# A change to a kernel

A Trainium2 kernel in raw Bass. Each change is traced through the code before it is run; then its result is given, and at the end why.

## The inputs

From the reference program:

~~~python
kernel_name = 'mk_gnn_ffn_d1_gnn_r8_1947c7'
~~~

The reference program's inputs, by name, type and shape:

~~~text
x: float32 [2500, 512]
src: int32 [40000]
dst: int32 [40000]
L0_gnn_W_e: float32 [8, 512, 64]
L0_gnn_W_r: float32 [8, 512, 64]
L0_gnn_a: float32 [8, 320]
L0_ffn_Wg: float32 [512, 8]
L0_ffn_W1: float32 [8, 512, 256]
L0_ffn_b1: float32 [8, 256]
L0_ffn_W2: float32 [8, 256, 512]
L0_ffn_b2: float32 [8, 512]
~~~

## The kernel

This version passes the check below. Parts that the changes do not touch are left out, as marked.

~~~python
from contextlib import ExitStack
import concourse.bass as bass
from concourse import mybir
F32 = mybir.dt.float32
BF16 = mybir.dt.bfloat16
I32 = mybir.dt.int32
U32 = mybir.dt.uint32
ALU = mybir.AluOpType
ACT = mybir.ActivationFunctionType
AX_X = mybir.AxisListType.X
P = 128
N = 2500
F = 512
NB = -(-N // P)
TAIL = N - (NB - 1) * P
HEADS = 8
D = F // HEADS
CH = F // P
# ... lines 19 to 28 left out
LC = GT * P
TW = F + HEADS
# ... lines 31 to 36 left out
EXPERTS = 8
HID = 256
HCH = HID // P
# ... lines 40 to 46 stand in the diff
    shape = list(ap.shape)
    shape[axis] = n
    return ap.to_broadcast(shape)
# ... lines 50 to 52 left out
    def sb(self, name, shape, dt=F32):
        return self.ctx.enter_context(self.nc.sbuf_tensor(name, shape, dt))
    def ps(self, name, shape, dt=F32):
        return self.ctx.enter_context(self.nc.psum_tensor(name, shape, dt))
class Chain:
    def __init__(self, sem):
        self.sem, self.count = sem, 0
    def on(self, eng):
        def link(ins):
            self.mark(ins)
            eng.wait_ge(self.sem, self.count)
        return link
    def mark(self, ins):
        self.count += 1
        ins.then_inc(self.sem, 1)
# ... lines 68 to 74 left out
def project_and_sort(nc, k, sem, x, src, dst, we, wr, a, table_d, he_d):
    x_sb, hrs = k["x_sb"], k["hrs"]
    XB, SB, XT, AR = 6, 6, 4, 5
    with ExitStack() as ctx:
# ... lines 79 to 88 stand in the diff
        root = s.sb("root", [P, NB])
        rstd = s.sb("rstd", [P, NB])
        move = s.sb("move", [P, NB])
# ... lines 92 to 95 left out
        sq = s.sb("sq", [P, SB, HEADS, D])
        own = s.sb("own", [P, 2, HEADS])
        lin_sb = s.sb("lin_sb", [P, XB, 2 * HEADS])
        lin_src = s.sb("lin_src", [P, NB, HEADS])
        lin_rest = s.sb("lin_rest", [P, NB, HEADS])
# ... lines 101 to 113 left out
        shift = s.sb("shift", [P, P])
        window = s.sb("window", [P, 64], BF16)
        minus_bf = s.sb("minus_bf", [P, P], BF16)
# ... lines 117 to 123 stand in the diff
        part_b = key[0][:, :].bitcast(I32)[:, 0:Q]
        t_ps = s.ps("t_ps", [P, 2, F])
        r_ps = s.ps("r_ps", [P, 2, F])
# ... lines 127 to 136 stand in the diff
        less_hi, less_mid, row_ready = sem("hi_taken"), sem("mid_taken"), sem("row_ready")
        row_out = [sem(f"row_out{j}") for j in range(XB)]
# ... lines 139 to 142 left out
        with nc.Block() as block:
            @block.sync
            def _(sp):
                sp.dma_start(src_i[:, :], src.rearrange("(p t) -> p t", t=EC)).then_inc(loaded, 16)
                sp.dma_start(dst_i[:, :], dst.rearrange("(p t) -> p t", t=EC)).then_inc(loaded, 16)
                load_x = lambda c: sp.dma_start(x_sb[:, 4 * c:4 * c + 4, :],
                                                x[512 * c:512 * (c + 1), :].rearrange("(b p) f -> p b f", p=P)).then_inc(xin[c], 16)
                load_x(0)
                for c in range(CH):
                    sp.dma_start(w_r[:, c, :].rearrange("p (h d) -> p h d", h=HEADS),
                                 wr[:, c * P:(c + 1) * P, :].rearrange("h p d -> p h d")).then_inc(wrin, 16)
                for c in range(CH):
                    sp.dma_start(w_e[:, c, :].rearrange("p (h d) -> p h d", h=HEADS),
                                 we[:, c * P:(c + 1) * P, :].rearrange("h p d -> p h d")).then_inc(wein, 16)
# ... lines 157 to 159 left out
                sp.dma_start(x_sb[:, 16:NB - 1, :],
                             x[2048:(NB - 1) * P, :].rearrange("(b p) f -> p b f", p=P)).then_inc(xin[4], 16)
                sp.wait_ge(tail_clear, 1)
                sp.dma_start(x_sb[0:TAIL, NB - 1, :], x[(NB - 1) * P:N, :]).then_inc(xin[4], 16)
# ... lines 164 to 169 left out
            def _(pool):
# ... lines 171 to 177 left out
                link(pool.memset(k["ident"][:, :], 0.0))
                pool.affine_select(out=k["ident"][:, :], in_=k["ident"][:, :], compare_op=ALU.not_equal,
# ... lines 180 to 186 left out
                link(pool.tensor_scalar(minus_bf[:, :], k["ident"][:, :], -1.0, None, ALU.mult))
                pool.nop().then_inc(ident_made, 1)
                link(pool.tensor_copy(k["ident_bf"][:, :], k["ident"][:, :]))
                link(pool.memset(k["ones"][:, :], 1.0))
                link(pool.affine_select(out=k["before"][:, :], in_=k["ones"][:, :], compare_op=ALU.is_gt,
                                        fill=0.0, base=0, pattern=[[1, P]], channel_multiplier=-1))
# ... lines 193 to 198 stand in the diff
                                            compare_op=ALU.not_equal, fill=1.0, base=-t,
                                            pattern=[[0, CH], [-TG, STRIPS], [0, 2]], channel_multiplier=1))
                pool.nop().then_inc(ident_made, 1)
                for b in range(NB):
                    pool.wait_ge(row_ready, b // 2 + 1)
                    pool.dma_start(table_d[b * P:(b + 1) * P, :], row[:, b % XB, :]).then_inc(row_out[b % XB], 16)
                for j in range(XB):
# ... lines 206 to 213 stand in the diff
                    if t == 0:
                        act.wait_ge(loaded, 32)
# ... lines 216 to 218 left out
                def take_root(n):
                    act.wait_ge(rready, n + 1)
                    act.activation(root[:, STAT_PARTS[n]], var[:, STAT_PARTS[n]], ACT.Sqrt).then_inc(rdone, 1)
# ... lines 222 to 227 left out
                def turned(b):
# ... lines 229 to 231 left out
                    act.copy(xt[:, b % XT, :, :], t_ps[:, b % 2, :].rearrange("p (c n) -> p c n", c=CH)).then_inc(xt_ready, 1)
                def keep_rows(b):
# ... lines 234 to 237 left out
                    act.copy(row[:, b % XB, 0:F], r_ps[:, j, :])
                    if b >= SB:
                        act.wait_ge(row_ready, (b - SB) // 2 + 1)
                    act.activation(sq[:, b % SB, :, :].rearrange("p h d -> p (h d)"), r_ps[:, j, :], ACT.Square)
                    act.copy(hrs[:, b, 0, :], r_ps[:, j, :]).then_inc(hi_ready, 1)
                def keep_he(b):
# ... lines 244 to 247 left out
                    act.copy(he[:, j, :], e_ps[:, j, :]).then_inc(he_ready, 1)
                def keep_mid(b):
                    act.wait_ge(less_hi, b + 1)
                    act.copy(hrs[:, b, 1, :], r_ps[:, b % 2, :]).then_inc(mid_ready, 1)
                def keep_lo(b):
                    act.wait_ge(less_mid, b + 1)
                    act.copy(hrs[:, b, 2, :], r_ps[:, b % 2, :]).then_inc(lo_ready, 1)
# ... lines 255 to 260 stand in the diff
                for t in range(8, 14):
# ... lines 262 to 273 stand in the diff
                    if b + 1 < NB:
                        turned(b + 1)
# ... lines 276 to 286 left out
            def _(pe):
                def turn(b):
# ... lines 289 to 291 left out
                    for c in range(CH):
                        last = pe.transpose(t_ps[:, b % 2, c * P:(c + 1) * P], xn[:, b % 2, c * P:(c + 1) * P], k["ident"][:, :])
                    last.then_inc(tp, 1)
                def project_r(b):
# ... lines 296 to 298 left out
                    for c in range(CH):
                        if b == 0:
                            pe.wait_ge(wrin, 16 * CH)
                        last = pe.matmul(r_ps[:, b % 2, :], xt[:, b % XT, c, :], w_r[:, c, :], start=(c == 0), stop=(c == CH - 1))
                    last.then_inc(hr_done, 1)
                def project_e(b):
                    if b >= 2:
                        pe.wait_ge(he_ready, b - 1)
                    if b == 0:
                        pe.wait_ge(wein, 16 * CH)
                    for c in range(CH):
                        last = pe.matmul(e_ps[:, b % 2, :], xt[:, b % XT, c, :], w_e[:, c, :], start=(c == 0), stop=(c == CH - 1))
                    last.then_inc(he_done, 1)
                def project_lin(b):
                    pe.wait_ge(linr, 1)
                    if b >= 1:
                        pe.wait_ge(lin_ready, b)
                    for c in range(CH):
                        last = pe.matmul(l_ps[:, 0:2 * HEADS], xt[:, b % XT, c, :], lin[:, c, :], start=(c == 0), stop=(c == CH - 1))
                    last.then_inc(lin_done, 1)
                def take_hi(b):
                    pe.wait_ge(hi_ready, b + 1)
                    pe.matmul(r_ps[:, b % 2, :], minus_bf[:, :], hrs[:, b, 0, :], start=False, stop=False,
                              skip_group_check=True).then_inc(less_hi, 1)
                def take_mid(b):
                    pe.wait_ge(mid_ready, b + 1)
                    pe.matmul(r_ps[:, b % 2, :], minus_bf[:, :], hrs[:, b, 1, :], start=False, stop=True,
# ... lines 326 to 331 left out
                def turn_key(point):
                    for n, at_point in enumerate(KEY_TURNS):
                        if at_point == point:
                            pe.wait_ge(key_out, n + 1)
# ... lines 336 to 346 stand in the diff
                    project_r(b)
                    if b >= 1:
                        take_mid(b - 1)
                    turn_key(2 * b)
                    project_e(b)
                    take_hi(b)
                    if b >= 2:
                        project_lin(b - 2)
# ... lines 355 to 361 stand in the diff
            def _(dve):
                link = k["dve_chain"].on(dve)
                mark = k["dve_chain"].mark
                at = [0]
                def prepare(n, first):
                    cols = STAT_PARTS[n]
                    if first:
                        for b in range(cols.start, cols.stop):
                            if b % 4 == 0:
                                dve.wait_ge(xin[b // 4], 16 if b < 16 else 32)
# ... lines 372 to 376 left out
                        dve.tensor_scalar(var[:, cols], mv[:, cols, 1], EPS, None, ALU.add).then_inc(rready, 1)
                    else:
# ... lines 379 to 401 stand in the diff
                    mark(dve.tensor_tensor(lin_src[:, b:b + 2, :], terms[:, :, 0:HEADS], own[:, :, :], ALU.add))
                    dve.tensor_tensor(row[:, b % XB:b % XB + 2, F:TW], terms[:, :, HEADS:], own[:, :, :], ALU.add).then_inc(row_ready, 1)
                    dve.wait_ge(row_ready, i + 1)
                def exchange(h, mirror=False, out=None):
# ... lines 406 to 412 left out
                    mark(dve.tensor_tensor(pairs(out)[:, :, 0, :], low, to(high), ALU.min))
                    link(dve.tensor_tensor(pairs(out)[:, :, 1, :], high, to(low), ALU.max))
                def sort_inside(n):
                    exchange(1 << (n - 1), mirror=True)
                    for e in range(n - 2, -1, -1):
                        exchange(1 << e)
# ... lines 419 to 437 left out
                def come_back(n):
                    dve.nop().then_inc(key_out, 1)
                    dve.wait_ge(key_turned, n + 1)
                    link(dve.tensor_copy(key[at[0]][:, :], k_ps[:, :]))
                def make_signs():
                    dve.wait_ge(lines_made, 1)
                    for m in range(8):
                        mark(dve.tensor_scalar(bit_i[:, m:m + 1], line_i[:, m:m + 1], m, 1,
# ... lines 446 to 449 left out
                    mark(dve.tensor_copy(turn_sign[:, 0:1], sign[:, 0:1]))
                    link(dve.tensor_tensor(turn_sign[:, 1:8], sign[:, 0:7], sign[:, 1:8], ALU.mult))
                    pads = slice(96, P)
# ... lines 453 to 457 left out
                    link(dve.tensor_tensor(lo[pads, :], odd[pads, :], lo[pads, :], ALU.subtract))
                    link(dve.tensor_scalar(odd[pads, :], sign[pads, 0:1], -256.0, 256.0, ALU.mult, ALU.add))
                    link(dve.tensor_scalar(span[pads, :], span[pads, :], float(-TOP), None, ALU.add))
                def insert_pads():
                    pads = slice(96, P)
                    dve.wait_ge(tallied, NB)
                    link(dve.tensor_reduce(need[pads, :], k_ps[pads, 0:EC], AX_X, ALU.add))
# ... lines 465 to 477 left out
                sort_inside(1)
                sort_inside(2)
                prepare(0, True)
                sort_inside(3)
# ... lines 482 to 502 stand in the diff
                    for e in range(m - 1, -1, -1):
                        exchange(1 << e, out=turn_in if e == 0 else None)
# ... lines 505 to 513 stand in the diff
                                     k_ps[:, :].rearrange("e (c p) -> e p c", c=CH)[:, 0:G, :]))
                link(dve.tensor_scalar(part_b, whole_b, PAD, None, ALU.bitwise_and))
                link(dve.tensor_scalar(pad_b, part_b, float(PAD), None, ALU.is_equal))
                mark(dve.scalar_tensor_tensor(k["target"][:, :], pad_b, float(-PAD), part_b, ALU.mult, ALU.add))
                link(dve.tensor_scalar(k["tile_block_i"][:, :], whole_b, 19, None, ALU.logical_shift_right))
                link(dve.tensor_scalar(part_b, whole_b, 12, P - 1, ALU.logical_shift_right, ALU.bitwise_and))
                link(dve.scalar_tensor_tensor(k["local"][:, :], pad_b, float(P), part_b, ALU.mult, ALU.add))
                link(dve.tensor_copy(whole, turn_in[:, :]))
                link(dve.tensor_scalar(part, whole, PAD, None, ALU.bitwise_and))
                link(dve.tensor_scalar(is_pad, part, float(PAD), None, ALU.is_equal))
                link(dve.tensor_scalar(part, whole, 12, P - 1, ALU.logical_shift_right, ALU.bitwise_and))
                link(dve.scalar_tensor_tensor(k["local_rows"][:, :], is_pad, float(P), part, ALU.mult, ALU.add))
                link(dve.tensor_scalar(part, whole, 12, None, ALU.logical_shift_right))
# ... lines 527 to 534 stand in the diff
                link(dve.tensor_copy(k["lins"][:, :, 0, :], lin_src[:, :, :]))
                link(dve.tensor_tensor(lin_rest[:, :, :], lin_src[:, :, :], k["lins"][:, :, 0, :], ALU.subtract))
                link(dve.tensor_copy(k["lins"][:, :, 1, :], lin_rest[:, :, :]))
                link(dve.tensor_tensor(k["lins"][:, :, 2, :], lin_rest[:, :, :], k["lins"][:, :, 1, :], ALU.subtract))
def score_edges(nc, k, sem, a, table_d, local_d):
    RING = 4
    hrs, lins, att = k["hrs"], k["lins"], k["att"]
    with ExitStack() as ctx:
# ... lines 543 to 549 left out
        first = home[:, 0:LC]
# ... lines 551 to 554 left out
        lin_sum = s.sb("lin_sum", [P, GT, HEADS])
# ... lines 556 to 571 left out
        ain, wready = sem("score_a_in"), sem("score_weights")
# ... lines 573 to 575 left out
        lin_summed = sem("lin_summed")
# ... lines 577 to 584 left out
        with nc.Block() as block:
            @block.sync
            def _(sp):
                for half in range(2):
                    for n, piece in enumerate((3, 4)):
                        sp.dma_start(raw[half * D:(half + 1) * D, n, :],
                                     a.rearrange("(c t) f -> f c t", t=2)[piece * D:(piece + 1) * D, :, half],
                                     allow_slow_non_contiguous=True).then_inc(ain, 16)
                sp.dma_start(local_d[:, :], k["local_rows"][0:G, :]).then_inc(local_out, 16)
                sp.wait_ge(local_out, 16)
                for n, (tg, st) in enumerate(order):
                    if n >= RING:
                        sp.wait_ge(hots, n - RING + 1)
                    sp.dma_start(spread[:, n % RING, :], local_d[st * TG + tg, :].partition_broadcast(P)).then_inc(locs[n % RING], 16)
# ... lines 599 to 613 left out
            def _(dve):
                link = k["dve_chain"].on(dve)
                mark = k["dve_chain"].mark
                mark(dve.memset(heads[:, :], 0.0))
                mark(dve.memset(extra[:, :, :, :, :, :], 0.0))
                link(dve.memset(cin[:, :, :, :, :], 0.0))
                mark(dve.memset(heads[0:D, 30:31], 1.0))
                mark(dve.memset(heads[D:P, 31:32], 1.0))
                dve.wait_ge(ain, 64)
                link(dve.tensor_scalar(raw[:, 1, :], raw[:, 1, :], -0.5, None, ALU.mult))
                mark(dve.tensor_tensor(by_abs[:, :, :], bcast(heads[:, :], 1, CH), bcast(raw[:, 0, :], 2, 62), ALU.mult))
                link(dve.tensor_tensor(by_square[:, :, :], bcast(heads[:, :], 1, CH), bcast(raw[:, 1, :], 2, 62), ALU.mult))
                dve.nop().then_inc(wready, 1)
# ... lines 627 to 629 left out
                def subtract(n, t):
# ... lines 631 to 634 left out
                    dve.tensor_tensor(row, row, gs_ps[:, (GT * n + t) % 3, :], ALU.subtract).then_inc(dready, 1)
# ... lines 636 to 638 left out
                def add_lin(n):
# ... lines 640 to 642 left out
                    dve.tensor_reduce(lin_sum[:, :, :], lin_ps[:, n % 2, 0:GT * 3 * HEADS].rearrange("p (t i h) -> p t h i", t=GT, i=3),
                                      AX_X, ALU.add).then_inc(lin_summed, 1)
                    dve.wait_ge(lin_summed, n + 1)
# ... lines 646 to 653 left out
                def lead_penalties():
                    dve.wait_ge(penned, TG + 1)
                    mark(dve.memset(lead[:, 0:1], 0.0))
                    link(dve.tensor_tensor_scan(lead[:, 1:L], pen[:, 1:L], pen[:, 1:L], 0.0, ALU.min, ALU.min))
                    mark(dve.tensor_tensor(ends[:, 0:1], lead[:, L - 1:L], pen[:, 0:1], ALU.add))
                    mark(dve.tensor_tensor(ends[:, 2:3], lead[:, L - 1:L], pen[:, L:L + 1], ALU.add))
                def strip_scores(tg, step):
# ... lines 661 to 667 left out
                    if step == 2:
                        link(dve.tensor_tensor(first, al[:, lo:hi], lead[:, lo:hi], ALU.add))
                    if step == 3:
                        link(dve.tensor_reduce(fpart[:, tg:tg + 1], first, AX_X, ALU.max))
# ... lines 672 to 674 left out
                for n in range(G + 2):
                    if n < G:
                        subtract(n, 0)
                    if multiplies(n - 2):
                        times(n - 2, 3)
                    if n < G:
                        subtract(n, 1)
# ... lines 682 to 685 left out
                    if n < G:
                        subtract(n, 2)
                    if multiplies(n - 1):
                        times(n - 1, 1)
                    if n < G:
                        subtract(n, 3)
# ... lines 692 to 702 left out
                mark(dve.tensor_copy(ends[:, 1:2], fw[:, L - 1:L]))
                link(dve.tensor_reduce(ends[:, 3:4], fpart[:, :], AX_X, ALU.max))
                dve.nop().then_inc(ask, 1)
# ... lines 706 to 709 left out
                mark(dve.tensor_tensor_scan(flat(run, 0), flat(hm, 0), flat(hm, 1), -BIG, ALU.add, ALU.max))
                link(dve.tensor_tensor_scan(flat(run, 1)[:, ::-1], flat(hm, 2)[:, ::-1], flat(hm, 3)[:, ::-1], -BIG,
                                            ALU.add, ALU.max))
                mark(dve.tensor_copy(cin[:, 0, :, 1:16, :].rearrange("p c s h -> p c h s"), run[:, 0, :, :, 0:15]))
                link(dve.tensor_copy(cin[:, 1, :, 0:15, :].rearrange("p c s h -> p c h s"), run[:, 1, :, :, 1:16]))
                dve.nop().then_inc(ask, 1)
                dve.wait_ge(cols_down, 1)
                mark(dve.tensor_tensor(carry[:, 0:1], pen[:, 0:1], gs_ps[:, 0, 0:1], ALU.add))
                link(dve.tensor_tensor(carry[:, 1:2], pen[:, L:L + 1], gs_ps[:, 0, 1:2], ALU.add))
                for tg in range(TG - 1, -1, -1):
# ... lines 720 to 724 left out
                    dve.tensor_tensor(al[:, lo:hi], al[:, lo:hi], lead[:, lo:hi], ALU.subtract).then_inc(shift_done, 1)
            @block.tensor
            def _(pe):
# ... lines 728 to 735 left out
                def blocks_of(n):
                    tg, st = order[n]
                    q = (st * TG + tg) * GT
                    _, blocks = nc.values_load_multi_w_load_instructions(
                        k["tile_block_i"][0:1, q:q + GT], engines=[mybir.EngineType.PE], min_val=0, max_val=NB - 1,
                        skip_runtime_bounds_check_because="a tile's block is the upper part of a source node's number")
                    return blocks
                def fetch(n, t, blk):
# ... lines 744 to 747 left out
                    for piece in range(3):
                        pe.matmul(gs_ps[:, (GT * n + t) % 3, :], h, hrs[:, bass.ds(blk, 1), piece, :].rearrange("p a f -> p (a f)"),
                                  start=(piece == 0), stop=(piece == 2))
                    if t == 0 and n >= 2:
                        pe.wait_ge(extras, n - 1)
                    pe.matmul(lin_ps[:, n % 2, t * 3 * HEADS:(t + 1) * 3 * HEADS], h,
                              lins[:, bass.ds(blk, 1), :, :].rearrange("p a i f -> p (a i f)"),
                              start=True, stop=True).then_inc(gathered, 1)
                def turn(n, c):
# ... lines 757 to 759 left out
                    for t in range(GT):
                        last = pe.transpose(d_ps[:, c % 2, t * P:(t + 1) * P], gd[:, n % RING, t, c * P:(c + 1) * P],
                                            k["ident"][:, :])
                    last.then_inc(dturned, 1)
                def reduce(n):
# ... lines 765 to 767 left out
                    column = slice(30 - 2 * st, 62 - 2 * st)
# ... lines 769 to 782 left out
                    if st == STRIPS - 1:
                        pe.wait_ge(extras, n + 1)
                        for t in range(GT):
                            last = pe.matmul(sc_ps[:, t * P:(t + 1) * P],
                                             extra[:, tg % 2, t, :, :, :].rearrange("p c s h -> p (c s h)"), k["ident"][:, :],
# ... lines 788 to 800 left out
                for c in range(4):
                    last = pe.transpose(lin_row[0:1, c * P:(c + 1) * P], ends[:, c:c + 1], k["ident"][:, :])
                last.then_inc(rows_up, 1)
                pe.wait_ge(ask, 2)
                for c in range(2):
                    last = pe.transpose(gs_ps[:, 0, c:c + 1], cin[:, c, :, :, :].rearrange("p c s h -> p (c s h)"), k["ident"][0:1, 0:1])
                last.then_inc(cols_down, 1)
                for n in range(TG):
# ... lines 809 to 812 left out
                    for t in range(GT):
                        lo = tg * LC + t * P
                        last = pe.transpose(d_ps[:, n % 2, t * P:(t + 1) * P], fw[:, lo:lo + P], k["ident"][:, :])
                    last.then_inc(att_turned, 1)
            @block.scalar
            def _(act):
                act.wait_ge(wready, 1)
                def weigh(n, c):
                    j = n % 2
                    act.wait_ge(dturned, CH * n + c + 1)
                    if n >= 2:
                        act.wait_ge(red, n - 1)
                    act.activation(ab[:, j, c, :], d_ps[:, c % 2, :], ACT.Abs).then_inc(abr, 1)
                    if n in SQUARED:
                        act.activation(uv[:, j, c, :], d_ps[:, c % 2, :], ACT.Square).then_inc(ur, 1)
                    else:
                        act.wait_ge(abr, CH * n + c + 1)
                        act.activation(uv[:, j, c, :], ab[:, j, c, :], ACT.Identity, bias=raw[:, 0, c:c + 1],
                                       scale=raw[:, 1, c:c + 1]).then_inc(ur, 1)
                def keep(tg):
                    act.wait_ge(summed, tg + 1)
                    act.copy(al[:, tg * LC:(tg + 1) * LC], sc_ps[:, :]).then_inc(kept, 1)
                for n in range(G + 1):
                    if n < G:
                        for c in range(CH):
                            weigh(n, c)
                    if n >= STRIPS and n % STRIPS == 0:
                        keep(n // STRIPS - 1)
                for n in range(TG):
# ... lines 842 to 844 left out
                    if n >= 1:
                        act.wait_ge(att_turned, n)
                        act.copy(att[:, (tg + 1) * GT:(tg + 2) * GT, :, :, :].rearrange("p t c s h -> p (t c s h)"),
                                 d_ps[:, (n - 1) % 2, :]).then_inc(att_kept, 1)
                act.wait_ge(att_turned, TG)
                act.copy(att[:, 0:GT, :, :, :].rearrange("p t c s h -> p (t c s h)"), d_ps[:, (TG - 1) % 2, :]).then_inc(att_kept, 1)
def sum_messages(nc, k, sem, x, he_d):
# ... lines 852 to 856 left out
    with ExitStack() as ctx:
        s = Space(nc, ctx)
        g = s.sb("g", [P, RING, GT, CH, 2, D])
        msg = s.sb("msg", [P, RING, GT, CH, 2, D])
        off = s.sb("off", [P, RING, GT, P])
        hot = s.sb("hot", [P, RING, GT, P])
        rden = s.sb("rden", [P, NB, HEADS])
# ... lines 864 to 871 left out
        def blocks_of(n, engine):
            q = first_tile(n)
            _, blocks = nc.values_load_multi_w_load_instructions(
                k["tile_block_i"][0:1, q:q + GT], engines=[engine], min_val=0, max_val=NB - 1,
                skip_runtime_bounds_check_because="a tile's block is the upper part of a source node's number")
            return blocks
        with nc.Block() as block:
# ... lines 879 to 884 left out
            def _(pool):
# ... lines 886 to 894 left out
                for b in range(NB):
                    row = accs[:, b, :].rearrange("p (h d) -> p h d", h=HEADS)
                    pool.tensor_tensor(row, row, bcast(rden[:, b, :], 2, D), ALU.mult).then_inc(scaled, 1)
# ... lines 898 to 917 left out
            def _(dve):
# ... lines 919 to 921 left out
                for n in range(G + 1):
# ... lines 923 to 930 left out
                    for t in range(GT):
                        if n < G:
                            weight = att[:, tg * GT + t, 0:HV, strip, :]
                            dve.tensor_tensor(msg[:, r, t, 0:HV, :, :], g[:, r, t, 0:HV, :, :], bcast(weight, 3, D),
# ... lines 935 to 956 left out
            def _(pe):
                pe.wait_ge(den_clear, 1)
                for n in range(G):
# ... lines 960 to 962 left out
                    for t in range(GT):
# ... lines 964 to 971 left out
                        pe.matmul(den_ps[:, bass.ds(blocks[t] * HEADS, HEADS)], hot[:, r, t, :], att[:, tg * GT + t, :, strip, :],
                                  start=False, stop=True, skip_group_check=True).then_inc(den_done, 1)
def route(nc, k, sem, wg, w1, b1, w2, b2, xn_d, slot_d):
    x_sb, st = k["x_sb"], k["st"]
    XR = 10
    GB = 4
    with ExitStack() as ctx:
# ... lines 979 to 985 left out
        spare = s.sb("spare", [P, NT, 2], I32)
# ... lines 987 to 1021 left out
        l_ps = s.ps("l2_ps", [EXPERTS, GB * P])
# ... lines 1023 to 1030 left out
        with nc.Block() as block:
            @block.sync
            def _(sp):
                sp.dma_start(wg_sb[:, :, :], wg.rearrange("(c p) e -> p c e", p=P)).then_inc(wgin, 16)
                sp.wait_ge(ready, 2)
                sp.dma_start(slot_d[0:NT * P, :].rearrange("(p t) w -> p t w", p=P), spare[:, :, :]).then_inc(filled, 16)
# ... lines 1037 to 1044 left out
                sp.dma_start(k["b1_sb"][:, :, :].rearrange("p e h -> p (e h)"),
                             b1.rearrange("e h -> (e h)").partition_broadcast(P)).then_inc(win, 16)
                for e in range(EXPERTS):
                    sp.dma_start(k["w2_sb"][:, e, :, :], w2[e, :, :].rearrange("(c p) f -> p c f", p=P)).then_inc(win, 16)
                sp.dma_start(k["b2_sb"][:, :, :].rearrange("p e f -> p (e f)"),
                             b2.rearrange("e f -> (e f)").partition_broadcast(P)).then_inc(win, 16)
# ... lines 1051 to 1056 left out
            def _(pool):
                pool.iota(spare[:, :, 1:2], pattern=[[1, NT], [0, 1]], base=2 * NB * P, channel_multiplier=NT).then_inc(ready, 1)
                pool.memset(spare[:, :, 0:1], 0).then_inc(ready, 1)
# ... lines 1060 to 1078 left out
            def _(act):
                act.wait_ge(rready, 1)
                act.activation(root[:, :], var[:, :], ACT.Sqrt).then_inc(rdone, 1)
                def keep(group):
# ... lines 1083 to 1085 left out
                    act.copy(lt[:, :], l_ps[:, :]).then_inc(kept, 1)
                for b in range(NB):
# ... lines 1088 to 1091 left out
                    act.copy(xt[:, group % 2, :, t * P:(t + 1) * P],
# ... lines 1093 to 1099 left out
            def _(pe):
                pe.wait_ge(wgin, 16)
                def logits(group):
# ... lines 1103 to 1105 left out
                    for c in range(CH):
                        last = pe.matmul(l_ps[:, :], wg_sb[:, c, :], xt[:, group % 2, c, :], start=(c == 0), stop=(c == CH - 1))
                    last.then_inc(logit, 1)
                def turn_back(group):
                    pe.wait_ge(kept, group + 1)
                    for t in range(GB):
                        last = pe.transpose(g_ps[:, group * GB + t, :], lt[:, t * P:(t + 1) * P],
                                            k["ident"][0:EXPERTS, 0:EXPERTS])
                    last.then_inc(gated, 1)
                for b in range(NB):
# ... lines 1116 to 1118 left out
                    for c in range(CH):
                        last = pe.transpose(t_ps[:, b % 2, c * P:(c + 1) * P], xn[:, b % XR, c * P:(c + 1) * P], k["ident"][:, :])
# ... lines 1121 to 1131 left out
            def _(dve):
# ... lines 1133 to 1137 left out
                dve.nop().then_inc(rready, 1)
                dve.wait_ge(rdone, 1)
                link(settle_roots(dve, link, mv[:, :, 0], var[:, :], root[:, :], rstd[:, :], move[:, :]))
                for b in range(NB):
# ... lines 1142 to 1144 left out
                    dve.tensor_scalar(xn[:, b % XR, :], x_sb[:, b, :], mv[:, b, 0:1], rstd[:, b:b + 1],
                                      ALU.subtract, ALU.mult).then_inc(xn_ready, 1)
# ... lines 1147 to 1151 left out
                link(dve.tensor_tensor(dump[:, :, :], dump[:, :, :], bcast(v3[:, :], 1, 2), ALU.mult))
                link(dve.tensor_scalar(rankw[:, :], k["iota"][:, 0:EXPERTS], -1.0, float(EXPERTS), ALU.mult, ALU.add))
                dve.wait_ge(gated, NB // GB)
                ex3 = lambda v: bcast(v, 2, EXPERTS)
                link(dve.tensor_copy(g[:, :, :], g_ps[:, :, :]))
                link(dve.tensor_reduce(v3[:, :], g[:, :, :], AX_X, ALU.max))
                dve.tensor_tensor(lg[:, :, :], g[:, :, :], ex3(v3[:, :]), ALU.subtract).then_inc(lgr, 1)
                dve.wait_ge(exped, 1)
                link(dve.tensor_reduce(v3[:, :], lg[:, :, :], AX_X, ALU.add))
                link(dve.reciprocal(v3[:, :], v3[:, :]))
                link(dve.tensor_tensor(g[:, :, :], lg[:, :, :], ex3(v3[:, :]), ALU.mult))
                def pick(src, n):
                    m = mask[:, n, :, :]
                    link(dve.tensor_reduce(best[:, n, :], src[:, :, :], AX_X, ALU.max))
                    link(dve.tensor_tensor(m, src[:, :, :], ex3(best[:, n, :]), ALU.is_equal))
                    link(dve.tensor_tensor(m, m, bcast(rankw[:, :], 1, NB), ALU.mult))
                    link(dve.tensor_reduce(v3[:, :], m, AX_X, ALU.max))
# ... lines 1169 to 1175 left out
                dve.tensor_reduce(count[:, :], used[:, :, :], AX_X, ALU.add).then_inc(counted, 1)
                flat = lambda ap: ap.rearrange("p e b -> p (e b)")
                link(dve.tensor_tensor_scan(flat(slot[:, :, :]), flat(gate[:, :, :]), flat(used[:, :, :]), 0.0, ALU.mult, ALU.add))
                link(dve.tensor_tensor(slot[:, :, :], slot[:, :, :], used[:, :, :], ALU.subtract))
# ... lines 1180 to 1184 left out
                link(dve.tensor_tensor(start[:, :], ends[:, :], nt[:, :], ALU.subtract))
                link(dve.scalar_tensor_tensor(base[:, :], start[:, :], float(P), c_ps[:, 0, 0:EXPERTS], ALU.mult, ALU.add))
                link(dve.tensor_tensor(slot[:, :, :], slot[:, :, :], bcast(base[:, :], 2, NB), ALU.add))
                for n in range(2):
                    link(dve.tensor_tensor(picked[:, :, :], mask[:, n, :, :], slot[:, :, :].rearrange("p e b -> p b e"), ALU.mult))
                    link(dve.tensor_reduce(pos[:, n, :], picked[:, :, :], AX_X, ALU.add))
# ... lines 1191 to 1195 left out
                link(dve.tensor_tensor(cmp[:, :, :], bcast(tf[:, :], 2, EXPERTS - 1), bcast(start[:, 1:], 1, NT), ALU.is_ge))
                link(dve.tensor_reduce(te[:, :], cmp[:, :, :], AX_X, ALU.add))
# ... lines 1198 to 1201 left out
                dve.tensor_tensor(k["share"][:, :, :], best[:, :, :], bcast(v3[:, :], 1, 2), ALU.mult)
def experts(nc, k, sem, xn_d, pairs_d):
    R = 4
    w1, w2, b1, b2 = k["w1_sb"], k["w2_sb"], k["b1_sb"], k["b2_sb"]
    with ExitStack() as ctx:
# ... lines 1207 to 1238 left out
        with nc.Block() as block:
            @block.gpsimd
            def _(pool):
                def gather(n, r):
                    pool.tensor_copy(token[:, r:r + 1], k["slots"][:, bass.ds(n, 1), 0]).then_inc(gix, 1)
                    pool.wait_ge(gix, n + 1)
                    pool.nop(nofuse=True)
                    pool.indirect_dma_start(xr[:, r, :], None, xn_d,
                                            bass.IndirectOffsetOnAxis(ap=token[:, r:r + 1], axis=0)).then_inc(got[r], 16)
                def scatter(n, r, i):
# ... lines 1249 to 1253 left out
                    pool.nop(nofuse=True)
# ... lines 1255 to 1276 left out
            def _(pe):
                def turn_hidden(n, j):
# ... lines 1279 to 1281 left out
                    for c in range(HCH):
                        last = pe.transpose(ht_ps[:, j, c * P:(c + 1) * P], ga[:, j, c * P:(c + 1) * P], k["ident"][:, :])
                    last.then_inc(h_turned, 1)
                def turn(n, r, i):
# ... lines 1286 to 1289 left out
                    for c in range(CH):
                        last = pe.transpose(xt_ps[:, j, c * P:(c + 1) * P], xr[:, r, c * P:(c + 1) * P], k["ident"][:, :])
# ... lines 1292 to 1326 left out
            def _(act):
                def step(n, r, i):
                    j = r % 2
                    known = isinstance(n, int)
                    if not (known and n < 2):
# ... lines 1332 to 1334 left out
                        act.copy(ht[:, j, :, :], ht_ps[:, j, 0:HID].rearrange("p (c n) -> p c n", c=HCH)).then_inc(ht_ready, 1)
                    if not (known and n >= NT):
# ... lines 1337 to 1339 left out
                        act.copy(xt[:, j, :, :], xt_ps[:, j, :].rearrange("p (c n) -> p c n", c=CH)).then_inc(xtr, 1)
# ... lines 1341 to 1374 left out
def combine(nc, k, sem, pairs_d, out):
    x_sb = k["x_sb"]
    G = 4
    with ExitStack() as ctx:
# ... lines 1379 to 1381 left out
        first, both, stored = sem("first_added"), sem("both_added"), sem("stored")
        with nc.Block() as block:
            @block.sync
            def _(sp):
# ... lines 1386 to 1394 left out
                for g in range(NB // G):
                    full = G if g < NB // G - 1 else G - 1
                    sp.wait_ge(both, (g + 1) * G)
# ... lines 1398 to 1402 left out
            def _(dve):
                for b in range(NB):
                    rows = slice(0, P if b < NB - 1 else TAIL)
                    if b % G == 0:
                        dve.wait_ge(pin[b // G], 32 if b // G < NB // G - 1 else 64)
                    for c, done in ((0, first), (1, both)):
                        if c == 1:
                            dve.wait_ge(first, b + 1)
                        dve.scalar_tensor_tensor(x_sb[rows, b, :], y[rows, c, b, :], k["share"][rows, c, b:b + 1],
                                                 x_sb[rows, b, :], ALU.mult, ALU.add).then_inc(done, 1)
def kernel_body(nc, x, src, dst, we, wr, a, wg, w1, b1, w2, b2, out):
# ... lines 1414 to 1420 left out
    with ExitStack() as ctx:
        s = Space(nc, ctx)
        sem = lambda name: ctx.enter_context(nc.semaphore(name))
        k = dict(
            ident=s.sb("ident", [P, P]), ident_bf=s.sb("ident_bf", [P, P], BF16),
# ... lines 1426 to 1429 left out
        with ExitStack() as graph:
# ... lines 1431 to 1438 left out
            with ExitStack() as scoring:
                e = Space(nc, scoring)
                k.update(
                    pick=e.sb("pick", [P, TG + 1, CH, 16, 2], BF16),
                    lins=e.sb("lins", [P, NB, 3, HEADS], BF16), local_rows=e.sb("local_rows", [P, F], BF16),
# ... lines 1444 to 1483 left out
~~~

## The check

Each version is built for the chip and then run in the instruction-level simulator with its race detector on. The run must end, and the outputs must be finite and agree with the reference within bounds. A version can fail by a data race, a semaphore race, a deadlock, NaN or inf, wrong values, a read of memory that it has not written, or a refusal by the build. The simulator fills memory that was never written with NaN and refuses most reads of bytes that still belong to an earlier tile.

## Change 1, to the kernel above

~~~diff
--- before.py
+++ after.py
@@ -40,7 +40,7 @@
 NT = (2 * N + EXPERTS * (P - 1)) // P
 SQUARED = frozenset(())
 STAT_PARTS = (slice(0, 4), slice(4, 12), slice(12, NB))
-KEY_TURNS = (29, 31, 34, 36, 38)
+KEY_TURNS = (33, 34, 39, 40, 41)
 assert EROWS * EC == E and Q * P >= E + (NB - 1) * (P - 1) and STRIPS * TG == G and EROWS <= 96 and EC <= F
 def bcast(ap, axis, n):
     ap = ap.unsqueeze(axis)
@@ -79,10 +79,11 @@
         s = Space(nc, ctx)
         w_e = s.sb("w_e", [P, CH, F])
         w_r = s.sb("w_r", [P, CH, F])
-        a_all = s.sb("a_all", [P, HEADS, 4 * D])
-        prod = s.sb("prod", [P, CH, HEADS, D])
+        a_prd = s.sb("a_prd", [P, HEADS, D])
+        a_rows = s.sb("a_rows", [P, 3, CH])
+        a_cols = s.sb("a_cols", [P, 2, CH, 2 * HEADS])
+        w_t = s.sb("w_turned", [P, 2, CH, F])
         lin = s.sb("lin", [P, CH, 2 * HEADS])
-        dif = s.sb("dif", [P, CH, HEADS])
         st = s.sb("st", [P, NB, 6])
         mv = s.sb("mv", [P, NB, 2])
         var = s.sb("var", [P, NB])
@@ -117,7 +118,7 @@
         key = [s.sb(f"key{j}", [P, F]) for j in range(2)]
         turn_in = s.sb("key_turn_in", [P, F])
         segment = number
-        spare = prod[:, :, :, :].rearrange("p c h d -> p (c h d)")
+        spare = w_t[:, 0, :, :].rearrange("p c f -> p (c f)")
         whole, part = spare[:, 0:F].bitcast(I32), spare[:, F:2 * F].bitcast(I32)
         is_pad, whole_b = spare[:, 2 * F:3 * F], spare[:, 3 * F:3 * F + Q].bitcast(I32)
         number_i = turn_in[:, :].bitcast(I32)
@@ -127,10 +128,11 @@
         e_ps = s.ps("e_ps", [P, 2, F])
         l_ps = s.ps("l_ps", [P, F])
         k_ps = s.ps("k_ps", [P, F])
-        xin = [sem(f"x_in{c}") for c in range(5)]
+        xin, arin = [sem(f"x_in{c}") for c in range(5)], sem("a_rows_in")
         wrin, wein, ain = sem("w_r_in"), sem("w_e_in"), sem("a_in")
         lines_made, ident_made, number_made, window_made, made = sem("lines_made"), sem("ident_made"), sem("number_made"), sem("window_made"), sem("constants_made")
         stats, rready, rdone, normed = sem("stats"), sem("var_ready"), sem("root_done"), sem("norm_ready")
+        w_turned, w_kept, cols_ready, lin_summed = sem("w_turned"), sem("w_kept"), sem("a_cols_ready"), sem("lin_weights")
         linr, xn_ready, tp, xt_ready = sem("lin_ready"), sem("xn_ready"), sem("x_turned"), sem("xt_ready")
         hr_done, he_done, lin_done = sem("hr_done"), sem("he_done"), sem("lin_done")
         he_ready, hi_ready, mid_ready, lo_ready, lin_ready = sem("he_ready"), sem("hi_ready"), sem("mid_ready"), sem("lo_ready"), sem("lin_copied")
@@ -193,6 +195,16 @@
                 link(pool.memset(shift[:, :], 0.0))
                 link(pool.affine_select(out=shift[:, :], in_=shift[:, :], compare_op=ALU.not_equal,
                                         fill=1.0, base=1, pattern=[[-1, P]], channel_multiplier=1))
+                link(pool.memset(a_cols[:, :, :, :], 0.0))
+                pool.wait_ge(arin, 16 * 6)
+                diagonal = lambda w, half, first: a_cols[half * D:(half + 1) * D, w, :, :].rearrange("p c x -> p (c x)")[:, first + half::2 * HEADS + 2]
+                for half in range(2):
+                    part = slice(half * D, (half + 1) * D)
+                    link(pool.tensor_copy(diagonal(0, half, 0), a_rows[part, 0, :]))
+                    link(pool.tensor_copy(diagonal(0, half, HEADS), a_rows[part, 1, :]))
+                    link(pool.tensor_scalar(diagonal(1, half, 0), a_rows[part, 2, :], -1.0, None, ALU.mult))
+                    link(pool.tensor_copy(diagonal(1, half, HEADS), a_rows[part, 2, :]))
+                pool.nop().then_inc(cols_ready, 1)
                 link(pool.memset(k["pick"][:, :, :, :, :], 0.0))
                 for t in range(TG + 1):
                     link(pool.affine_select(out=k["pick"][:, t, :, 0:STRIPS, :], in_=k["pick"][:, t, :, 0:STRIPS, :],
@@ -206,8 +218,12 @@
                     pool.wait_ge(row_out[j], 16 * len(range(j, NB, XB)))
             @block.scalar
             def _(act):
-                act.dma_start(a_all[:, :, 0:3 * D], a[:, 0:3 * D].partition_broadcast(P)).then_inc(ain, 16)
-                act.dma_start(a_all[:, :, 3 * D:], a[:, 4 * D:].partition_broadcast(P)).then_inc(ain, 16)
+                for half in range(2):
+                    for piece in range(3):
+                        act.dma_start(a_rows[half * D:(half + 1) * D, piece, :],
+                                      a.rearrange("(c t) f -> f c t", t=2)[piece * D:(piece + 1) * D, :, half],
+                                      allow_slow_non_contiguous=True).then_inc(arin, 16)
+                act.dma_start(a_prd[:, :, :], a[:, 4 * D:].partition_broadcast(P)).then_inc(ain, 16)
                 act.wait_ge(lines_made, 2)
                 act.activation(root[0:1, 0:1], edge[0:1, 0:1], ACT.Sqrt).then_inc(rdone, 1)
                 def tally(t):
@@ -255,6 +271,9 @@
                 def keep_lin(b):
                     act.wait_ge(lin_done, b + 1)
                     act.copy(lin_sb[:, b % XB, :], l_ps[:, 0:2 * HEADS]).then_inc(lin_ready, 1)
+                def keep_turned_weights(i):
+                    act.wait_ge(w_turned, i + 1)
+                    act.copy(w_t[:, i // CH, i % CH, :], (r_ps, e_ps)[i // 2 % 2][:, i % 2, :]).then_inc(w_kept, 1)
                 for t in range(8):
                     tally(t)
                 take_root(0)
@@ -262,12 +281,19 @@
                     tally(t)
                 normalise(0)
                 normalise(1)
+                for i in range(4):
+                    keep_turned_weights(i)
                 turned(0)
                 for t in range(14, NB):
                     tally(t)
-                take_root(1)
+                for i in range(4, 8):
+                    keep_turned_weights(i)
+                act.wait_ge(lin_summed, 1)
+                act.copy(lin[:, :, :], l_ps[:, 0:CH * 2 * HEADS].rearrange("p (c x) -> p c x", c=CH)).then_inc(linr, 1)
                 for b in range(NB):
                     if b == 1:
+                        take_root(1)
+                    if b == 7:
                         take_root(2)
                     if b + 2 < NB:
                         normalise(b + 2)
@@ -336,11 +362,33 @@
                             for c in range(CH):
                                 last = pe.transpose(k_ps[:, c * P:(c + 1) * P], turn_in[:, c * P:(c + 1) * P], k["ident"][:, :])
                             last.then_inc(key_turned, 1)
+                def turn_weights(i):
+                    w, q = (w_r, w_e)[i // CH], i % CH
+                    if i % CH == 0:
+                        pe.wait_ge((wrin, wein)[i // CH], 16 * CH)
+                    if i >= 4:
+                        pe.wait_ge(w_kept, i - 3)
+                    for c in range(CH):
+                        last = pe.transpose((r_ps, e_ps)[i // 2 % 2][:, i % 2, c * P:(c + 1) * P], w[:, c, q * P:(q + 1) * P], k["ident"][:, :])
+                    last.then_inc(w_turned, 1)
+                def weigh():
+                    pe.wait_ge(cols_ready, 1)
+                    pe.wait_ge(w_kept, 2 * CH)
+                    for c in range(CH):
+                        for i in range(2 * CH):
+                            last = pe.matmul(l_ps[:, c * 2 * HEADS:(c + 1) * 2 * HEADS], w_t[:, i // CH, i % CH, c * P:(c + 1) * P],
+                                             a_cols[:, 1 - i // CH, i % CH, :], start=(i == 0), stop=(i == 2 * CH - 1))
+                    last.then_inc(lin_summed, 1)
                 pe.wait_ge(window_made, 1)
                 count_blocks(0, 14)
                 pe.wait_ge(ident_made, 2)
+                for i in range(4):
+                    turn_weights(i)
                 turn(0)
                 count_blocks(14, NB)
+                for i in range(4, 8):
+                    turn_weights(i)
+                weigh()
                 for b in range(NB):
                     if b + 1 < NB:
                         turn(b + 1)
@@ -355,7 +403,9 @@
                     turn_key(2 * b + 1)
                 take_mid(NB - 1)
                 project_lin(NB - 2)
+                turn_key(2 * NB)
                 project_lin(NB - 1)
+                turn_key(2 * NB + 1)
                 pe.wait_ge(key_out, 6)
                 pe.matmul(k_ps[:, 0:1], shift[:, :], segment[:, F - 1:F], start=True, stop=True).then_inc(key_turned, 1)
             @block.vector
@@ -379,23 +429,11 @@
                         dve.wait_ge(rdone, n + 2)
                         settle_roots(dve, link, mv[:, cols, 0], var[:, cols], root[:, cols], rstd[:, cols],
                                      move[:, cols]).then_inc(normed, 1)
-                def weigh():
-                    dve.wait_ge(ain, 32)
-                    dve.wait_ge(wrin, 16 * CH)
-                    dve.wait_ge(wein, 16 * CH)
-                    w4e = w_e[:, :, :].rearrange("p c (h d) -> p c h d", h=HEADS)
-                    w4r = w_r[:, :, :].rearrange("p c (h d) -> p c h d", h=HEADS)
-                    for w, piece, out in ((w4r, 2, dif[:, :, :]), (w4e, 0, lin[:, :, 0:HEADS]), (w4e, 1, lin[:, :, HEADS:])):
-                        link(dve.tensor_tensor(prod[:, :, :, :], w, bcast(a_all[:, :, piece * D:(piece + 1) * D], 1, CH), ALU.mult))
-                        link(dve.tensor_reduce(out, prod[:, :, :, :], AX_X, ALU.add))
-                    mark(dve.tensor_tensor(lin[:, :, 0:HEADS], lin[:, :, 0:HEADS], dif[:, :, :], ALU.subtract))
-                    dve.tensor_tensor(lin[:, :, HEADS:], lin[:, :, HEADS:], dif[:, :, :], ALU.add).then_inc(linr, 1)
-                    link(dve.tensor_scalar(a_all[:, :, 3 * D:], a_all[:, :, 3 * D:], 0.5, None, ALU.mult))
                 def finish(i):
                     b = 2 * i
                     dve.wait_ge(hi_ready, b + 2)
                     both = sq[:, b % SB:b % SB + 2, :, :]
-                    link(dve.tensor_tensor(both, both, bcast(a_all[:, :, 3 * D:], 1, 2), ALU.mult))
+                    link(dve.tensor_tensor(both, both, bcast(a_prd[:, :, :], 1, 2), ALU.mult))
                     link(dve.tensor_reduce(own[:, :, :], both, AX_X, ALU.add))
                     dve.wait_ge(lin_ready, b + 2)
                     terms = lin_sb[:, b % XB:b % XB + 2, :]
@@ -482,21 +520,24 @@
                 prepare(0, False)
                 sort_inside(4)
                 sort_inside(5)
-                weigh()
                 prepare(1, True)
                 sort_inside(6)
                 prepare(1, False)
                 prepare(2, True)
+                dve.wait_ge(ain, 16)
+                link(dve.tensor_scalar(a_prd[:, :, :], a_prd[:, :, :], 0.5, None, ALU.mult))
                 sort_inside(7)
+                finish(0)
+                sort_inside(8)
                 prepare(2, False)
-                sort_inside(8)
-                finish(0)
+                finish(1)
                 sort_inside(9)
                 insert_pads()
+                finish(2)
                 for m in range(1, 6):
                     merge_near(m)
                     merge_inside()
-                    finish(m)
+                    finish(m + 2)
                 for m in (6, 7):
                     sign_for(m, out=turn_in)
                     come_back(2 * m - 12)
@@ -505,9 +546,9 @@
                     come_back(2 * m - 11)
                     merge_inside(out=turn_in if m == 7 else None)
                     if m == 6:
-                        finish(6)
+                        finish(8)
                 dve.nop().then_inc(key_out, 1)
-                finish(7)
+                finish(9)
                 pad_b = key[1][:, 0:Q]
                 dve.wait_ge(key_turned, 5)
                 link(dve.tensor_copy(whole_b.rearrange("e (p c) -> e p c", c=CH),
@@ -527,8 +568,6 @@
                 link(dve.scalar_tensor_tensor(segment[:, :], part, 2.0, is_pad, ALU.mult, ALU.add))
                 dve.nop().then_inc(key_out, 1)
                 mark(dve.tensor_tensor(k["runs"][:, 1:F], segment[:, 1:F], segment[:, 0:F - 1], ALU.is_equal))
-                finish(8)
-                finish(9)
                 dve.wait_ge(key_turned, 6)
                 link(dve.tensor_tensor(k["runs"][:, 0:1], segment[:, 0:1], k_ps[:, 0:1], ALU.is_equal))
                 link(dve.memset(k["runs"][0:1, 0:1], 0.0))
~~~

### Trace

1. Hunks in order.
   - `KEY_TURNS` becomes (33, 34, 39, 40, 41).
   - `a_all`, `prod`, `dif` go; `a_prd`, `a_rows`, `a_cols`, `w_t` come.
   - `spare` now aliases `w_t[:, 0]`.
   - New semaphores: `arin`, `w_turned`, `w_kept`, `cols_ready`, `lin_summed`.
   - Pool fills `a_cols` and signals `cols_ready`.
   - The scalar queue loads `a_rows` with six DMAs and `a_prd` with one.
   - Scalar gains `keep_turned_weights`, the `lin` copy, and later `take_root(1)` and `take_root(2)`.
   - PE gains `turn_weights` (r_ps, e_ps) and `weigh` (l_ps), plus two late `turn_key` calls.
   - DVE loses `weigh`, and its `finish` calls move earlier.

2. Space. Removed per partition: 2048 + 2048 + 32 floats, 16512 bytes. Added: 512 + 12 + 128 + 4096 = 4748 floats, 18992 bytes. Growth is 2480 bytes; the total cannot be formed.

3. Is `a_cols` filled correctly? `diagonal` flattens (c x) to 64 and starts at `first + half` with step 18, so element c sits at 16c + (first + 2c + half). For first=8, half=1 that is 9, 27, 45, 63: four elements, matching the four of `a_rows[part, piece, :]`. `a_rows` holds a[2c+half, piece·64+d], and weight column 128c + 64half + d is head 2c+half. Six DMAs give 96, and `pool.wait_ge(arin, 16 * 6)` waits for the full total. The `link` calls end in waits before `pool.nop().then_inc(cols_ready, 1)`. Sound.

4. Does the new product match the old? `turn_weights(i)` puts W transposed in a bank, and `keep_turned_weights` stores it in `w_t[:, i // CH, i % CH]`. The matmul pairs i // CH = 0 (w_r) with `a_cols[:, 1]`, holding −a2 and +a2, and i // CH = 1 (w_e) with `a_cols[:, 0]`, holding a0 and a1. That equals e·a0 − r·a2 and e·a1 + r·a2. The four column groups in `l_ps` run one after another; the Trainium skill's PSUM page says `first_mm` clears bits and not data, so finished groups survive.

5. PSUM reuse. i = 0..3 use r0, r1, e0, e1; i = 4 waits `w_kept` ≥ 1 and i = 7 waits ≥ 4, so each bank has been copied out. `weigh` waits `w_kept` ≥ 8 before `project_r(0)` can write r0. `project_lin(0)` waits `linr` ≥ 1, now raised by the scalar copy out of `l_ps`. These close.

6. Does the late use of `spare` overwrite `w_t` while PE reads it? DVE's printed writes to it follow `dve.wait_ge(key_turned, 5)`, an increment on a transpose issued after `weigh`. The TensorE page gives matmuls program-order completion, so these writes are ordered. Any use in the left-out lines cannot be judged.

7. The moved roots. `prepare(1, False)` waits `rdone` ≥ 3: the dummy, root 0, root 1. Scalar reaches `take_root(1)` at b=1, before `normalise(4)` at b=2; `take_root(2)` at b=7 precedes `normalise(12)` at b=10. On the printed lines scalar's b=0 trip asks DVE only for `prepare(0, ...)`. No cycle appears here. The removed DVE `weigh` also held waits on wrin and wein; `turn_weights` carries both at 64.

8. `a_prd`: one DMA, `dve.wait_ge(ain, 16)`, then a linked halving before `finish(0)`. Good.

9. Do the new key points agree with the moved `finish` calls? On PE, each trip of b runs `project_r(b)`, `take_mid(b-1)`, `turn_key(2 * b)`, `project_e(b)`, `take_hi(b)`, `project_lin(b - 2)`, `turn_key(2 * b + 1)`. Point 33 is the end of b=16; n=0 there waits `key_out` ≥ 1. By that point `project_lin` has run for blocks 0..14, so `lin_done` is 15 and `lin_ready` cannot exceed 15, since `keep_lin(b)` waits `lin_done` ≥ b+1.

10. Who raises `key_out` to 1? On DVE, `come_back(0)`, first trip of `for m in (6, 7)`. Before it in program order runs `for m in range(1, 6)` with `finish(m + 2)`, ending in `finish(7)`. There b = 14 and `dve.wait_ge(lin_ready, b + 2)` asks for 16. The sixteenth increment comes from `keep_lin(15)`, fed by `project_lin(15)`, which PE issues only at b=17, after points 33 and 34.

11. The circle: PE stands at point 33 for `key_out` 1; DVE stands in `finish(7)` for `lin_ready` 16; scalar cannot copy block 15's sums without `lin_done` 16. Could another increment break it? The other printed `key_out` increments come after both `come_back` rounds, and the final total of 6 matches four `come_back` calls plus two nops, leaving none earlier. `lin_ready` is raised only in `keep_lin`.

12. Cross-check on the passing code: `finish(5)`, needing 12, preceded `come_back(0)`, and point 29 is the end of b=14, where 13 sums are done. `finish(6)` needed 14 before `key_out` 3, at point 34, with 15 done. `finish(7)` came after `key_out` 5. So the old order had slack and the new one is short by exactly one block.

13. Remaining points: `finish(8)` needs 18 before `key_out` 3 at point 39, the end of b=19, where 18 are done. That pairing fits, as does `finish(9)`, which needs all 20 before DVE's wait for `key_turned` 5; point 41 follows `project_lin(19)`. Only the first point is too early.

14. Forecast: arithmetic and bank reuse hold on the printed lines, but the wait at point 33 and the wait in `finish(7)` require each other on every schedule. The expected failure is a hang among PE, DVE and scalar, before the graph phase ends.

Verdict before the run: it deadlocks (chance of passing: 3 in 100).

### Result

The version deadlocked.

~~~text
DeadlockException: Deadlock detected!
simulate(): machine quiescent with 16 timeline(s) still parked — deadlock:
  Core 0: DVE waits for ACT, ACT waits for PE, PE waits for DVE.
  The program has branches, so an instruction said to be still to come may never run.
  Core 0: DVE is stuck at I-1964 (TensorTensor, kernel.py:440): lin_copied (Sem134) is 15 and must be >= 16. ACT I-675 (TensorCopy, kernel.py:273) would add 1, but comes 9 instructions after I-661, where ACT is stuck; 4 more instructions would add to it.
  Core 0: ACT is stuck at I-661 (EventSemaphore, just before kernel.py:248): x_turned (Sem125) is 18 and must be >= 19. PE I-1292 (Matmult, kernel.py:319) would add 1, but comes 8 instructions after I-1283, where PE is stuck; 1
~~~

## Trying a fix

Steps 10 and 11 found it: DVE's `lin_copied` at 15 of 16 is `finish(7)`, and PE stands at point 33. Both early points must follow `project_lin(15)`, so 33 and 34 become 35 and 36, which leaves every moved `finish` in place.

~~~diff
--- before.py
+++ after.py
@@ -41,5 +41,5 @@
 SQUARED = frozenset(())
 STAT_PARTS = (slice(0, 4), slice(4, 12), slice(12, NB))
-KEY_TURNS = (33, 34, 39, 40, 41)
+KEY_TURNS = (35, 36, 39, 40, 41)
 assert EROWS * EC == E and Q * P >= E + (NB - 1) * (P - 1) and STRIPS * TG == G and EROWS <= 96 and EC <= F
 def bcast(ap, axis, n):
~~~

Point 35 ends the trip b=17, after `project_lin(15)`, so `lin_ready` can reach 16 before `key_out` 1 is needed. No printed `finish` lies between the first two `come_back` calls, so point 36 closes too. `finish(8)` has no slack at point 39, where exactly 18 sums exist, and left-out scalar lines could still hold one back. Later phases never ran, so a hidden fault remains possible. No space or count changes. Chance of passing: 87 in 100.

The patched version passed the check.

The run confirms that the circle is gone and that the zero slack of `finish(8)` at point 39 suffices in the simulator; the patched version was not run on a chip. The patch cures the fault. It gives up the places of two key turns, each two points later on PE, and keeps the rest of the change. Moving `finish(7)` behind the early `come_back` calls is another place to mend.

## Why change 1 failed

The rule, from the code, is that each engine meets its waits in program order, so a consumer's wait that precedes the release of its producer's queue must be covered by what the producer has already issued. A chip would hang too: the Trainium skill's hang guide lists unsatisfiable semaphore waits as a cause. Chip behaviour: not run. Before the change, one block of slack protected the first key turn.

The trace in hindsight. The forecast was right, and steps 9 to 11 decided it. Step 12's figures (12 against 13, 14 against 15) recount correctly. Step 13's fit for `finish(8)` (18 against 18 at point 39) counts PE only, with ACT's copy order left out; the patched version kept that pairing and passed. Step 13's "Only the first point is too early" overlooks point 34, in trip 17 before `project_lin(15)`: moving 33 alone would leave PE waiting there for `key_out` 2. Step 6 leaves earlier uses of `spare` unseen; the patched version keeps that alias and passed.

To carry over. When a consumer call is moved ahead of the signal that lets its producer queue continue, count how many blocks the producer has issued at that stall point and compare that with the consumer's wait value, trip by trip.
